# A change to a kernel

A Trainium2 kernel in raw Bass. Each change is traced through the code before it is run; then its result is given, and at the end why.

## The inputs

From the reference program:

~~~python
kernel_name = 'mk_vit_tower_cls_d1_tok_img1024_r4_6f9102'
~~~

The reference program's inputs, by name, type and shape:

~~~text
x: float32 [16, 3, 256, 256]
cls_tok: float32 [1, 1, 256]
L0_tok_scharr: float32 [2, 1, 3, 3]
L0_attn_WQ: float32 [256, 256]
L0_attn_WK: float32 [256, 256]
L0_attn_WV: float32 [256, 256]
L0_ffn_norm_gamma: float32 [256]
L0_ffn_slot_norm_gamma: float32 [256]
L0_ffn_slot_embeds: float32 [8, 128, 256]
L0_ffn_w1: float32 [8, 256, 1024]
L0_ffn_b1: float32 [8, 1024]
L0_ffn_w2: float32 [8, 1024, 256]
L0_ffn_b2: float32 [8, 256]
~~~

## The kernel

This version passes the check below. Parts that the changes do not touch are left out, as marked.

~~~python
import concourse.bass as bass
from concourse import mybir
from contextlib import ExitStack
def vit_tower(
    nc: bass.Bass,
    x: bass.AP,
    cls_tok: bass.AP,
    scharr: bass.AP,
    wq: bass.AP,
    wk: bass.AP,
    wv: bass.AP,
    norm_gamma: bass.AP,
# ... lines 13 to 19 left out
):
# ... lines 21 to 29 left out
    R = x.shape[2] // P
# ... lines 31 to 35 left out
    G = 4
    NG = B // G
    J = DH // P
    IT = 2 * G
    HE = E // 2
# ... lines 41 to 47 left out
    RMS = float(D) ** 0.5
# ... lines 49 to 51 left out
    with ctx:
        def sem(name):
            return ctx.enter_context(nc.semaphore(name))
# ... lines 55 to 87 left out
        edge = keep("edge", [P, G, R, D])
        hres = keep("hres", [P, G, R, D])
# ... lines 90 to 92 left out
        mv1 = keep("mv1", [P, G * R, 2])
        mv1_b = keep("mv1_b", [P, R, 2])
        mv2 = keep("mv2", [P, G * R, 2])
# ... lines 96 to 99 left out
        rstd1 = keep("rstd1", [P, G * R])
        ve2 = keep("ve2", [P, 2, G * R])
        sq2 = keep("sq2", [P, 2, G * R])
        rr2 = keep("rr2", [P, G * R])
        nn2 = keep("nn2", [P, G * R])
        rn2 = keep("rn2", [P, G * R])
        s2 = keep("s2", [P, G * R])
# ... lines 107 to 119 left out
        dtot = keep("dtot", [P, E])
        drinv = keep("drinv", [P, E])
# ... lines 122 to 139 left out
        xhat, xT_hi, xT_lo, g_hi, g_lo, v_hi, v_lo, masked, sm, prob, pT_hi, pT_lo, osum = phase(
            ("xhat", [P, 2, R, D], f32), ("xT_hi", [P, 2, C, NT], f32r), ("xT_lo", [P, 2, C, NT], f32r),
# ... lines 142 to 145 left out
        y, yT_hi, yT_lo, lsb, dT, y_hi, y_lo, d_hi, d3 = phase(
            ("y", [P, 2, R, D], f32), ("yT_hi", [P, C, NQ], f32r), ("yT_lo", [P, C, NQ], f32r),
            ("lsb", [P, 2, R, M], f32), ("dT", [P, E, NQ], f32),
# ... lines 149 to 193 left out
        rstd1_ready = sem("rstd1_ready")
        xhat_ready = sem("xhat_ready")
        xT_ready = sem("xT_ready")
        xT_rounded = sem("xT_rounded")
        xT_split = sem("xT_split")
        g_ready = sem("g_ready")
        g_rounded = sem("g_rounded")
        g_split = sem("g_split")
        v_ready = sem("v_ready")
        v_rounded = sem("v_rounded")
        v_split = sem("v_split")
        scores_ready = sem("scores_ready")
        scores_masked = sem("scores_masked")
        negm_ready = sem("negm_ready")
        prob_ready = sem("prob_ready")
        pT_ready = sem("pT_ready")
        pT_rounded = sem("pT_rounded")
        pT_split = sem("pT_split")
        attn_ready = sem("attn_ready")
        h_ready = sem("h_ready")
# ... lines 214 to 219 stand in the diff
        yT_ready = sem("yT_ready")
        yT_rounded = sem("yT_rounded")
        yT_split = sem("yT_split")
        logits_ready = sem("logits_ready")
        lsb_ready = sem("lsb_ready")
        cneg_ready = sem("cneg_ready")
        cexp_ready = sem("cexp_ready")
# ... lines 227 to 232 stand in the diff
        d_split = sem("d_split")
        dc3_ready = sem("dc3_ready")
        d3_ready = sem("d3_ready")
        d3_copied = sem("d3_copied")
        slots_ready = sem("slots_ready")
        slots_rounded = sem("slots_rounded")
        slots_split = sem("slots_split")
        w1_loaded = [sem(f"w1_loaded{k}") for k in range(2)]
        w2_loaded = [sem(f"w2_loaded{k}") for k in range(2)]
        b2_loaded = sem("b2_loaded")
        w1_rounded = sem("w1_rounded")
        w2_rounded = sem("w2_rounded")
        w1_split = sem("w1_split")
        w2_split = sem("w2_split")
        tile_free = sem("tile_free")
        gelu_done = sem("gelu_done")
        hidden_ready = sem("hidden_ready")
        hT_rounded = sem("hT_rounded")
        hT_split = sem("hT_split")
        eo_summed = sem("eo_summed")
        eo_rounded = sem("eo_rounded")
        eo_split = sem("eo_split")
        crinv_ready = sem("crinv_ready")
        ccls_copied = sem("ccls_copied")
        cT_ready = sem("cT_ready")
        cT_rounded = sem("cT_rounded")
        cT_split = sem("cT_split")
        outT_ready = sem("outT_ready")
        outT_copied = sem("outT_copied")
        fin_ready = sem("fin_ready")
        fin_done = sem("fin_done")
        out_stored = sem("out_stored")
        fcls_ready = sem("fcls_ready")
        fcls_done = sem("fcls_done")
        cls_stored = sem("cls_stored")
        block = ctx.enter_context(nc.Block())
        def apart(eng):
            eng.sem_inc(passed, 1)
        def over_groups(eng, body):
            with eng.Fori(0, NG - 1) as g:
                body(g, False)
            body(NG - 1, True)
        @block.sync
        def _(sp):
            rows = lambda a: a.rearrange("(c p) n -> p c n", p=P)
            pixels = lambda i: x[i].rearrange("c (p r) w -> p c (r w)", p=P)
            sp.dma_start(x_p[:, :, :], pixels(0)).then_inc(pe_x_loaded, 16)
            sp.dma_start(taps[:, :], scharr.rearrange("k a y x -> a (k y x)").to_broadcast([P, 18]))\
              .then_inc(const_loaded, 16)
            sp.dma_start(xrow[:, :, :], pixels(1)).then_inc(x_loaded, 16)
            sp.dma_start(clsrow[:, :], cls_tok[0].to_broadcast([P, D])).then_inc(const_loaded, 16)
            sp.dma_start(wq_n[:, :, :], rows(wq)).then_inc(const_loaded, 16)
            sp.dma_start(wk_n[:, :, :], rows(wk)).then_inc(const_loaded, 16)
            sp.dma_start(wv_n[:, :, :], rows(wv)).then_inc(const_loaded, 16)
            sp.dma_start(sn_n[:, :, :], slot_embeds.rearrange("e s d -> s e d")).then_inc(const_loaded, 16)
            sp.dma_start(b1_n[:, :], b1.rearrange("e (j p) -> (e j) p", p=P)).then_inc(const_loaded, 16)
            with nc.allow_non_contiguous_dma(reason="two columns of 128 scales"):
                sp.dma_start(gam[:, :], norm_gamma.rearrange("(c p) -> p c", p=P)).then_inc(const_loaded, 16)
                sp.dma_start(sgam[:, :], slot_norm_gamma.rearrange("(c p) -> p c", p=P))\
                  .then_inc(const_loaded, 16)
            def load_image(t, i):
                sp.wait_ge(gray_done, t)
                apart(sp)
# ... lines 296 to 303 left out
            def load_w1(g, e, q, w=None):
                n, k = (g * E + e) * (J // 2) + q, q % 2
                sp.wait_ge(w1_split, n + 1)
                apart(sp)
                sp.dma_start(w1_in[:, k, :, :], w1[e if w is None else w].rearrange("(c p) h -> p c h", p=P)
                             [:, :, 2 * q * P:(2 * q + 2) * P]).then_inc(w1_loaded[k], 16)
            def load_w2(g, e, q):
                n, k = (g * E + e) * (J // 2) + q, q % 2
                sp.wait_ge(w2_split, n + 1)
                apart(sp)
                sp.dma_start(w2_in[:, k, :, :], w2[e].rearrange("(j p) d -> p j d", p=P)
                             [:, 2 * q:2 * q + 2, :]).then_inc(w2_loaded[k], 16)
            def load_b2(g, e):
                sp.wait_ge(eo_summed, g * E + e + 1)
                apart(sp)
# ... lines 319 to 325 left out
            def group(g, last):
                def experts(pair, final):
                    t = g * G + 2 + pair
                    for odd in range(2):
                        e = pair * 2 + odd
                        for q in range(J // 2):
# ... lines 332 to 335 left out
                            elif not last:
                                load_w1(g, E, q + 2 - J // 2, 0)
                            load_w2(g, e, q)
                            if not last and not odd and q == 1:
                                sp.wait_ge(slots_split, (g + 1) * IT * C)
                                apart(sp)
                                load_image(t, t + G - 2)
                            if not last and odd and q == 0:
# ... lines 344 to 348 left out
                for b in range(G):
                    sp.wait_ge(fin_done, g * G + b + 1)
                    sp.dma_start(out[g * G + b, 1:1 + NQ, :].rearrange("(p r) d -> p r d", r=R),
                                 hres[:, b, :, :]).then_inc(out_stored, 16)
                sp.wait_ge(fcls_done, g + 1)
                apart(sp)
# ... lines 355 to 357 left out
            over_groups(sp, group)
            sp.wait_ge(out_stored, 16 * B + 1)
            sp.wait_ge(cls_stored, 16 * NG + 1)
        @block.gpsimd
        def _(pool):
            pool.sem_inc(tile_free, RING)
            pool.sem_inc(w1_split, 2)
            pool.sem_inc(w2_split, 2)
            for s in (eo_summed, out_stored, cls_stored):
                pool.sem_inc(s, 1)
            nc.gpsimd.memset(ident[:, :], 0.0).then_inc(pool_setup, 1)
            nc.gpsimd.memset(upper[:, :, :], 0.0).then_inc(pool_setup, 1)
            pool.wait_ge(pool_setup, 2)
            nc.gpsimd.affine_select(out=ident[:, :], in_=ident[:, :], compare_op=ALU.not_equal, fill=1.0,
                                    base=0, pattern=[[-1, P]], channel_multiplier=1).then_inc(masks_ready, 1)
            for r in range(R):
                v = upper[:, r, 0:NQ].rearrange("p (a b) -> p a b", a=R)
                nc.gpsimd.affine_select(out=v, in_=v, compare_op=ALU.is_ge, fill=1.0, base=r,
# ... lines 376 to 382 stand in the diff
                                            w1_hi[:, q, :, :].bitcast(f32), ALU.subtract).then_inc(w1_split, 1)
                def split_w2(e, q):
                    pool.wait_ge(w2_rounded, (g * E + e) * (J // 2) + q + 1)
                    nc.gpsimd.tensor_tensor(w2_lo[:, q % 2, :, :], w2_in[:, q % 2, :, :],
                                            w2_hi[:, q % 2, :, :].bitcast(f32), ALU.subtract)\
                      .then_inc(w2_split, 1)
                for q in range(3):
                    split_w1(0, q)
                split_w2(0, 0)
                with pool.Fori(0, E - 1) as e:
                    split_w1(e, 3)
                    for q in range(3):
                        split_w2(e, q + 1)
                        split_w1(e + 1, q)
                    split_w2(e + 1, 0)
# ... lines 398 to 403 stand in the diff
            def mm3(o, w_hi, w_lo, x_hi, x_lo, first, last, shared=False):
                nc.tensor.matmul(o, w_lo, x_hi, start=first, stop=False, skip_group_check=shared)
                nc.tensor.matmul(o, w_hi, x_lo, start=False, stop=False, skip_group_check=shared)
                return nc.tensor.matmul(o, w_hi, x_hi, start=False, stop=last, skip_group_check=shared)
            def transpose(o, i):
                return nc.tensor.transpose(o, i, ident[0:i.shape[0], 0:i.shape[0]])
            def conv(s, k, r):
                if k == 0 and r == 0:
                    pe.wait_ge(pe_gray_done, s + 1)
                    if s == 0:
                        pe.wait_ge(wmat_ready, 2)
                    else:
                        pe.wait_ge(pe_edge_summed, s)
                for dy in range(3):
                    shift, row = divmod(r + dy - 1, R)
                    for dx in range(3):
                        m = nc.tensor.matmul(acc_bank[k][:, r, :],
                                             wmat[:, 9 * k + 3 * dy + dx, 1 + shift:1 + shift + P],
# ... lines 422 to 490 left out
            def attn_xT(g, b):
                n = g * G + b
                pe.wait_ge(xhat_ready, n + 1)
                if b >= 2:
                    pe.wait_ge(xT_split, n - 1)
                for r in range(R):
                    for c in range(C):
                        m = transpose(bank(b % 2)[:, c * NQ + r * P:c * NQ + (r + 1) * P],
                                      xhat[:, b % 2, r, c * P:(c + 1) * P])
                m.then_inc(xT_ready, 1)
# ... lines 501 to 530 left out
            def attn_pT(g, b):
                n, k = g * G + b, b % 2
                pe.wait_ge(prob_ready, n + 1)
                for r in range(R):
                    for r2 in range(R):
                        m = transpose(bank(6)[:, r2 * NQ + r * P:r2 * NQ + (r + 1) * P],
                                      prob[:, k, r, r2 * P:(r2 + 1) * P])
                m.then_inc(pT_ready, 1)
            def attn_out(g, b):
                n, k = g * G + b, b % 2
                pe.wait_ge(pT_split, n + 1)
                pe.wait_ge(v_split, n + 1)
                if b >= 1:
                    pe.wait_ge(h_ready, n)
                for r in range(R):
                    for r2 in range(R):
                        m = mm3(bank(7)[:, r * D:(r + 1) * D], pT_hi[:, r2, r * P:(r + 1) * P],
                                pT_lo[:, r2, r * P:(r + 1) * P], v_hi[:, k, r2, :], v_lo[:, k, r2, :],
                                r2 == 0, r2 == R - 1)
                m.then_inc(attn_ready, 1)
            def disp_yT(g, b):
                n, i = g * G + b, g * IT + 2 * b
                pe.wait_ge(y_ready, n + 1)
                if b >= 1:
                    pe.wait_ge(lsb_ready, (i - 1) * R + 1)
                for r in range(R):
                    for c in range(C):
                        m = transpose(bank(0)[:, c * NQ + r * P:c * NQ + (r + 1) * P],
                                      y[:, b % 2, r, c * P:(c + 1) * P])
                m.then_inc(yT_ready, 1)
            def disp_logits(g, i):
                pe.wait_ge(yT_split, g * G + i // 2 + 1)
                if i >= 1:
                    pe.wait_ge(lsb_ready, (g * IT + i - 1) * R + R)
                h = slice(i % 2 * HM, (i % 2 + 1) * HM)
                for r in range(R):
                    if i >= 3 and r == 1:
                        pe.wait_ge(d3_copied, g * IT + i - 1)
                    for c in range(C):
                        m = mm3(bank(r), yT_hi[:, c, r * P:(r + 1) * P], yT_lo[:, c, r * P:(r + 1) * P],
                                snT_hi[:, c, h], snT_lo[:, c, h], c == 0, c == C - 1)
                    m.then_inc(logits_ready, 1)
            def disp_lT(g, i):
                pe.wait_ge(lsb_ready, (g * IT + i) * R + R)
                for a in range(HE):
                    if i >= 1 and a % 2 == 0:
                        pe.wait_ge(dT_exp, (g * IT + i - 1) * 2 + a // 2 + 1)
                    e = i % 2 * HE + a
# ... lines 579 to 583 left out
            def disp_dT(g, i):
                if i >= 1:
                    pe.wait_ge(d_split, g * IT + i)
                for a in range(HE):
                    if a % 2 == 0:
                        pe.wait_ge(dT_scaled, (g * IT + i) * 2 + a // 2 + 1)
                    for r in range(R):
                        m = transpose(bank(4 + r)[:, a * P:(a + 1) * P],
                                      dT[:, i % 2 * HE + a, r * P:(r + 1) * P])
# ... lines 593 to 595 left out
                for a in range(HE):
                    m = transpose(bank(1)[0:3, a * P:(a + 1) * P], dc3[:, i % 2 * HE + a, :])
                m.then_inc(d3_ready, 1)
            def disp_slots(g, i):
                b, k = i // 2, i % 2
                pe.wait_ge(y_split, g * G + b + 1)
# ... lines 602 to 675 left out
            def group(g, last):
# ... lines 677 to 717 left out
                apart(pe)
# ... lines 719 to 738 left out
                if not last:
# ... lines 740 to 748 left out
        def _(act):
# ... lines 750 to 754 left out
            def edge_abs(t, b, acc):
                act.wait_ge(conv_done, t + 1)
                nc.scalar.activation(edge[:, b, :, :], acc[0], ACT.Abs)
# ... lines 758 to 761 left out
            def pe_edge_abs(s):
                act.wait_ge(pe_conv_done, s + 1)
                nc.scalar.activation(edge[:, 2 * s, :, :], acc_bank[0], ACT.Abs)
# ... lines 765 to 807 left out
            def attn_front(g, b):
                n, k = g * G + b, b % 2
                act.wait_ge(xT_ready, n + 1)
# ... lines 811 to 835 left out
                m.then_inc(prob_ready, 1)
            def attn_pT(g, b):
                n = g * G + b
                act.wait_ge(pT_ready, n + 1)
                if b >= 1:
                    act.wait_ge(attn_ready, n)
                copy(pT_hi[:, :, :], bank(6).rearrange("p (r n) -> p r n", r=R)).then_inc(pT_rounded, 1)
            def disp_sqrt(g, half):
                act.wait_ge(ve2_ready, g * 2 + half + 1)
                q = slice(half * G * R // 2, (half + 1) * G * R // 2)
                nc.scalar.activation(sq2[:, :, q], ve2[:, :, q], ACT.Sqrt).then_inc(sq2_ready, 1)
            def disp_yT(g, b):
                n = g * G + b
                act.wait_ge(yT_ready, n + 1)
                if b >= 1:
                    act.wait_ge(logits_ready, (g * IT + 2 * b) * R)
                else:
                    act.wait_ge(scores_ready, (g + 1) * G)
                copy(yT_hi[:, :, :], bank(0).rearrange("p (c n) -> p c n", c=C)).then_inc(yT_rounded, 1)
            def disp_y(g, b):
                n, k = g * G + b, b % 2
                act.wait_ge(y_ready, n + 1)
                if b >= 2:
                    act.wait_ge(slots_ready, (g * IT + 2 * b - 2) * C)
                copy(y_hi[:, k, :, :], y[:, k, :, :]).then_inc(y_rounded, 1)
            def disp_lsb(g, i):
                b = i // 2
                if b >= 2:
                    act.wait_ge(lT_ready, (g * IT + i - 3) * 2)
                    act.wait_ge(cexp_ready, (g * G + b - 1) * R)
                if b == 1:
                    act.wait_ge(attn_ready, (g + 1) * G)
                for r in range(R):
                    act.wait_ge(logits_ready, (g * IT + i) * R + r + 1)
                    copy(lsb[:, b % 2, r, i % 2 * HM:(i % 2 + 1) * HM], bank(r)).then_inc(lsb_ready, 1)
            def disp_cexp(g, b):
                n = g * G + b
                for r in range(R):
                    act.wait_ge(cneg_ready, n * R + r + 1)
                    nc.scalar.activation(cexp[:, b, r, :], lsb[:, b % 2, r, :], ACT.Exp,
                                         bias=cneg[:, r:r + 1],
                                         accum_out=csum[:, b * R + r:b * R + r + 1]).then_inc(cexp_ready, 1)
            def disp_exp(g, i):
# ... lines 879 to 882 left out
                for q in range(2):
                    act.wait_ge(tneg_ready, (g * IT + i) * 2 + q + 1)
                    e0 = i % 2 * HE + 2 * q
                    for a in range(2):
                        nc.scalar.activation(dT[:, e0 + a, :], bank(2 + q)[:, a * NQ:(a + 1) * NQ], ACT.Exp,
                                             bias=tneg[:, e0 + a:e0 + a + 1],
                                             accum_out=dsum[:, e0 + a:e0 + a + 1])
                    nc.scalar.activation(ecls[:, e0:e0 + 2], tdl[:, e0:e0 + 2], ACT.Exp).then_inc(dT_exp, 1)
# ... lines 891 to 899 left out
            def slot_view(t, i, c):
                e = slice(i % 2 * HE, (i % 2 + 1) * HE)
# ... lines 902 to 945 left out
            def group(g, last):
# ... lines 947 to 966 left out
                disp_y(g, 0)
# ... lines 968 to 971 left out
                for i in range(IT):
# ... lines 973 to 987 left out
                    if i % 2 == 0 and i // 2 + 1 < G:
                        disp_y(g, i // 2 + 1)
                    if i % 2 == 0 and i >= 2:
                        disp_cexp(g, i // 2)
                    if i == IT - 3:
                        act.wait_ge(y_split, (g + 1) * G)
# ... lines 994 to 1002 left out
                def experts(pair, final):
                    for odd in range(2):
                        e = pair * 2 + odd
                        for j in range(2, J + 2):
# ... lines 1007 to 1010 left out
                            if j == 2 and not odd and not last:
# ... lines 1012 to 1014 left out
                            if j == 7 and odd and not last:
# ... lines 1016 to 1024 left out
                for b in range(G):
                    if b < G - 1:
                        comb_cT(g, b + 1)
                    if b == 0 and not last:
                        root1(g + 1)
                    comb_oT(g, b)
                if not last:
# ... lines 1032 to 1035 left out
        def _(dve):
            STT = nc.vector.scalar_tensor_tensor
            f = lambda t: t.bitcast(f32)
            def lo(o, value, hi):
                return nc.vector.tensor_tensor(o, value, f(hi), ALU.subtract)
# ... lines 1041 to 1048 left out
            def gray_sum(o, first, px, link):
                link(STT(first, px[:, 1, :].rearrange("p (r w) -> p r w", r=R), GRAY_W[1], first,
                         ALU.mult, ALU.add))
                return STT(o, px[:, 2, :].rearrange("p (r w) -> p r w", r=R), GRAY_W[2], first,
                           ALU.mult, ALU.add)
# ... lines 1054 to 1060 left out
            def conv_tap(t, tap, accs, link):
# ... lines 1062 to 1066 left out
                for k, acc in enumerate(accs):
                    w = taps[:, 9 * k + tap:9 * k + tap + 1]
                    if tap == 0:
                        m = nc.vector.tensor_scalar(acc, src, w, None, ALU.mult)
                    else:
                        m = STT(acc, src, w, acc, ALU.mult, ALU.add)
# ... lines 1073 to 1076 left out
            def edge_sum(t, b, acc, link):
                dve.wait_ge(abs_done, t + 1)
                e = edge[:, b, :, :]
                link(nc.vector.tensor_tensor(e, acc[1], e, ALU.add))
            def pe_edge_sum(s, link):
                dve.wait_ge(pe_abs_done, s + 1)
                e = edge[:, 2 * s, :, :]
                nc.vector.tensor_tensor(e, acc_bank[1], e, ALU.add).then_inc(pe_edge_summed, 1)
                dve.wait_ge(pe_edge_summed, s + 1)
            def edge_stats(b, link):
                for r in range(R):
                    link(nc.vector.bn_stats(st1[:, r, :], edge[:, b, r, :]))
                apart(dve)
# ... lines 1090 to 1092 left out
                nc.vector.tensor_copy(mv1[:, bass.ds(b * R, R), :], mv1_b[:, :, :]).then_inc(edge_done, 1)
# ... lines 1094 to 1104 left out
            link(nc.vector.tensor_scalar(taps[:, :], taps[:, :], 0.5, None, ALU.mult))
# ... lines 1106 to 1108 left out
            nc.vector.tensor_tensor(
                wmat[:, :, :], wide_id[:, :].rearrange("p (a n) -> p a n", a=1).to_broadcast([P, 18, P + 2]),
                taps[:, :].rearrange("p (a b) -> p a b", b=1).to_broadcast([P, 18, P + 2]), ALU.mult)\
# ... lines 1112 to 1115 left out
            link(nc.vector.tensor_tensor(gg[:, :], gam[:, :], sgam[:, :], ALU.mult))
# ... lines 1117 to 1121 left out
            link(nc.vector.reciprocal(srin[:, :], snorm[:, :]))
            for e in range(E):
                m = nc.vector.tensor_scalar(sn_n[:, e, :], sn_n[:, e, :], srin[:, e:e + 1], RMS, ALU.mult, ALU.mult)
            m.then_inc(dve_setup, 1)
            dve.wait_ge(act_setup, 3)
            link(nc.vector.reciprocal(csc[:, 0:1], csq[:, 0:1]))
            nc.vector.tensor_scalar(xc[:, :], clsrow[:, :], cmv[:, 0, 0:1], csc[:, 0:1], ALU.subtract, ALU.mult)\
# ... lines 1129 to 1135 left out
            for c in range(C):
                dve.wait_ge(act_setup, 6 + c)
                m = STT(snT_lo[:, c, :], bank(2 + 2 * c, 2), gg[:, c:c + 1], f(snT_hi[:, c, :]),
                        ALU.mult, ALU.subtract)
# ... lines 1140 to 1156 left out
            link(nc.vector.reciprocal(cf[:, 1:2], cf[:, 0:1]))
            link(nc.vector.tensor_tensor(cf[:, 2:3], cf[:, 0:1], cf[:, 1:2], ALU.mult))
            link(STT(hcls_b[:, :], vcls_b[:, :], cf[:, 2:3], clsrow[:, :], ALU.mult, ALU.add))
# ... lines 1160 to 1162 left out
            nc.vector.tensor_scalar(cve[:, 3:4], cmv[:, 1, 1:2], float(D), None, ALU.mult).then_inc(halo_zero, 1)
# ... lines 1164 to 1166 left out
            link(nc.vector.reciprocal(csc[:, 2:3], csq[:, 2:3]))
            link(nc.vector.tensor_tensor(csc[:, 3:4], csc[:, 2:3], csq[:, 3:4], ALU.mult))
            link(nc.vector.tensor_scalar(csc[:, 4:5], csc[:, 3:4], 1e-12, None, ALU.max))
            link(nc.vector.reciprocal(csc[:, 5:6], csc[:, 4:5]))
            link(STT(csc[:, 6:7], csc[:, 5:6], RMS, csc[:, 2:3], ALU.mult, ALU.mult))
            nc.vector.tensor_scalar(yc[:, :], hcls_b[:, :], cmv[:, 1, 0:1], csc[:, 6:7], ALU.subtract, ALU.mult)\
# ... lines 1173 to 1181 left out
            dve.wait_ge(pe_setup, 7)
            lcls = bank(2)[:, 0:2 * E].rearrange("p (e k) -> p e k", k=2)[:, :, 0]
            nc.vector.tensor_copy(lclsT[:, :], lcls)
            nc.vector.tensor_scalar(nlclsT[:, :], lcls, -1.0, None, ALU.mult)
            link(nc.vector.reduce_max(cmax[:, :], bank(4, 2), axis=AX.X))
            nc.vector.tensor_scalar(cnegm[:, :], cmax[:, :], -1.0, None, ALU.mult).then_inc(dve_setup, 1)
            dve.wait_ge(act_setup, 13)
            nc.vector.reciprocal(rcls[:, :], csumc[:, :])
            dve.wait_ge(act_setup, 16)
            lo(ccls_lo[:, :, 0], cexpT[:, :], ccls_hi[:, :, 0]).then_inc(dve_setup, 1)
            dve.wait_ge(dve_setup, 9)
            SETUP_LINKS = link.n
            edge_sum(0, 1, acc_sbuf[0], tokens)
            edge_stats(1, tokens)
            for tap in range(7, 9):
                conv_tap(1, tap, acc_sbuf[1], tokens)
            pe_edge_sum(1, tokens)
            edge_stats(2, tokens)
# ... lines 1200 to 1215 stand in the diff
                lo(xT_lo[:, k, :, 0:NQ], bank(k).rearrange("p (c n) -> p c n", c=C), xT_hi[:, k, :, 0:NQ])\
                    .then_inc(xT_split, 1)
            def attn_g(g, b):
                dve.wait_ge(g_rounded, g * G + b + 1)
                STT(g_lo[:, :, :], bank(2).rearrange("p (c n) -> p c n", c=C), SCALE, f(g_hi[:, :, :]),
                    ALU.mult, ALU.subtract).then_inc(g_split, 1)
            def attn_v(g, b):
                k = b % 2
                dve.wait_ge(v_rounded, g * G + b + 1)
                lo(v_lo[:, k, :, :], bank(3).rearrange("p (r n) -> p r n", r=R), v_hi[:, k, :, :])\
                    .then_inc(v_split, 1)
            def attn_mask(g, b, link):
                n = g * G + b
                dve.wait_ge(scores_ready, n + 1)
                s = bank(4, 2).rearrange("p (r n) -> p r n", r=R)[:, :, 0:NT]
                link(STT(masked[:, :, :], s, 0.0, upper[:, :, :], ALU.is_equal, ALU.max))
                if b >= 1:
                    dve.wait_ge(prob_ready, n)
                STT(sm[:, :, :], masked[:, :, :], -BIG, s, ALU.mult, ALU.add).then_inc(scores_masked, 1)
                dve.wait_ge(scores_masked, n + 1)
                link(nc.vector.reduce_max(mx[:, :], sm[:, :, :], axis=AX.X))
                nc.vector.tensor_scalar(negm[:, :], mx[:, :], -1.0, BIG / 10, ALU.mult, ALU.min)\
# ... lines 1238 to 1241 left out
            def attn_res(g, b, link):
                n, k = g * G + b, b % 2
                if b == 0:
                    dve.wait_ge(out_stored, 16 * G * g + 1)
                dve.wait_ge(prob_ready, n + 1)
                link(nc.vector.reciprocal(arinv[:, :], asum[:, k, :]))
                dve.wait_ge(attn_ready, n + 1)
                for r in range(R):
                    m = STT(osum[:, r, :], vcls_b[:, :], prob[:, k, r, NQ:NQ + 1], bank(7)[:, r * D:(r + 1) * D],
                            ALU.mult, ALU.add)
                link(m)
                for r in range(R):
                    m = STT(hres[:, b, r, :], osum[:, r, :], arinv[:, r:r + 1], edge[:, b, r, :],
                            ALU.mult, ALU.add)
                m.then_inc(h_ready, 1)
                dve.wait_ge(h_ready, n + 1)
                for r in range(R):
                    m = nc.vector.bn_stats(st2[:, r, :], hres[:, b, r, :])
                link(m)
                apart(dve)
# ... lines 1262 to 1268 stand in the diff
                link(nc.vector.reciprocal(rr2[:, q], sq2[:, 0, q]))
# ... lines 1270 to 1276 stand in the diff
                nc.vector.tensor_scalar(ve2[:, 1, q], mv2[:, q, 1], float(D), None, ALU.mult)\
# ... lines 1278 to 1288 stand in the diff
                                                ALU.subtract, ALU.mult)
                m.then_inc(y_ready, 1)
            def disp_split_y(g, b):
                n, k = g * G + b, b % 2
                dve.wait_ge(y_rounded, n + 1)
                lo(y_lo[:, k, :, :], y[:, k, :, :], y_hi[:, k, :, :]).then_inc(y_split, 1)
            def disp_yT(g, b):
# ... lines 1296 to 1304 stand in the diff
                    link(nc.vector.reduce_max(cmx[:, r:r + 1], lsb[:, b % 2, r, :], axis=AX.X))
                    nc.vector.tensor_scalar(cneg[:, r:r + 1], cmx[:, r:r + 1], -1.0, None, ALU.mult)\
                      .then_inc(cneg_ready, 1)
            def disp_maxT(g, i, link):
                for q in range(2):
                    e0 = i % 2 * HE + 2 * q
                    e = slice(e0, e0 + 2)
                    dve.wait_ge(lT_ready, (g * IT + i) * 2 + q + 1)
                    link(nc.vector.reduce_max(tmx[:, e], bank(2 + q).rearrange("p (e n) -> p e n", e=2),
# ... lines 1314 to 1332 stand in the diff
                nc.vector.tensor_copy(dc3[:, s, 1], f(dclsh[:, s]))
                lo(dc3[:, s, 2], dcls[:, s], dclsh[:, s]).then_inc(dc3_ready, 1)
            def disp_d(g, i):
                dve.wait_ge(d_rounded, g * IT + i + 1)
                lo(d_lo[:, i % 2, :, :], bank(4, 2).rearrange("p (r n) -> p r n", r=R), d_hi[:, i % 2, :, :])\
                    .then_inc(d_split, 1)
            def slot_view(t, i, c):
                e = slice(i % 2 * HE, (i % 2 + 1) * HE)
                return t[:, e, c * W + i // 2 * P:c * W + (i // 2 + 1) * P]
            def disp_slots(g, i):
                for c in range(C):
                    dve.wait_ge(slots_rounded, (g * IT + i) * C + c + 1)
                    STT(slot_view(slot_lo, i, c), bank(6 + c).rearrange("p (e m) -> p e m", m=P),
                        gam[:, c:c + 1], f(slot_view(slot_hi, i, c)), ALU.mult, ALU.subtract)\
                        .then_inc(slots_split, 1)
            def split_hidden(g, e, j):
                dve.wait_ge(hT_rounded, (g * E + e) * J + j + 1)
                lo(hT_lo[:, j % RING, :], bank(j % RING), hT_hi[:, j % RING, :]).then_inc(hT_split, 1)
# ... lines 1351 to 1361 left out
                                        ALU.add).then_inc(eo_summed, 1)
            def expert_lo(g, e):
                dve.wait_ge(eo_rounded, g * E + e + 1)
                lo(slot_lo[:, e, :], eo_f[:, :], slot_hi[:, e, :]).then_inc(eo_split, 1)
            def comb_cT(g, b, ks=range(E // 2)):
                n = g * G + b
                for k in ks:
                    dve.wait_ge(cT_rounded, n * E // 2 + k + 1)
                    lo(cT_lo[b % 2][:, 2 * k:2 * k + 2, 0:NQ], bank(k).rearrange("p (e n) -> p e n", e=2),
                       cT_hi[b % 2][:, 2 * k:2 * k + 2, 0:NQ]).then_inc(cT_split, 1)
            def comb_cls(k):
                nc.vector.tensor_copy(cT_hi[k][:, :, NQ:NT], ccls_hi[:, :, :])
                nc.vector.tensor_copy(cT_lo[k][:, :, NQ:NT], ccls_lo[:, :, :]).then_inc(ccls_copied, 1)
            def comb_fin(g, b):
                n = g * G + b
                dve.wait_ge(fin_ready, n + 1)
                for r in range(R):
                    q = b * R + r
# ... lines 1380 to 1386 stand in the diff
                    nc.vector.tensor_copy(xT_hi[:, k, :, NQ:NT], xcls_hi[:, :, :])
# ... lines 1388 to 1404 stand in the diff
                    attn_mask(g, b, link)
                    if b < G - 1:
# ... lines 1407 to 1412 stand in the diff
                        attn_res(g, b - 1, link)
                    if b == G - 2:
                        disp_vars(g, 0)
                    if b < G - 1:
# ... lines 1417 to 1456 stand in the diff
                    link = Link(token_link, TOKEN_LINKS + (t - 2) * T_LINKS)
                    for odd in range(2):
                        e = pair * 2 + odd
                        for j in range(2, J + 2):
                            if j < J:
                                split_hidden(g, e, j)
                            elif not (final and odd):
                                split_hidden(g, e + 1, j - J)
                            if j in (3, 5):
                                round_w2(g, e, j // 2 + 1)
                            if j == 7 and not (final and odd):
                                round_w2(g, e + 1, 0)
                            step = odd * J + j - 2
                            if last:
                                continue
                            if step == 1:
                                gray_rest(t, acc_bank, link)
                            if 4 <= step < 13:
# ... lines 1475 to 1484 left out
                            comb_cT(g, 0, [E // 2 - 1])
                        if not (final and odd):
                            round_w2(g, e + 1, 1)
                        expert_lo(g, e)
                    assert last or link.n == T_LINKS
                round_w2(g, 0, 0)
                split_hidden(g, 0, 0)
                split_hidden(g, 0, 1)
                round_w2(g, 0, 1)
                if not last:
                    nc.vector.memset(gray[:, :, :], 0.0).then_inc(halo_zero, 1)
                with dve.Fori(0, E // 2 - 1) as pair:
                    experts(pair, False)
                experts(E // 2 - 1, True)
                comb_cls(1)
                nc.vector.reciprocal(crinv[:, :], csum[:, :]).then_inc(crinv_ready, 1)
                dve.wait_ge(crinv_ready, g + 1)
                for b in range(G):
# ... lines 1503 to 1509 stand in the diff
                    attn_front(g + 1, 0)
                    attn_front(g + 1, 1)
                comb_fin(g, G - 1)
                dve.wait_ge(fcls_ready, g + 1)
                dve.wait_ge(cls_stored, 16 * g + 1)
                STT(fcls[:, :], ps[0:G, 512 * 7:512 * 7 + D], rcls[0:G, :], hcls_b[0:G, :], ALU.mult, ALU.add)\
                    .then_inc(fcls_done, 1)
            over_groups(dve, group)
_INS = ['x', 'cls_tok', 'L0_tok_scharr', 'L0_attn_WQ', 'L0_attn_WK', 'L0_attn_WV', 'L0_ffn_norm_gamma',
        'L0_ffn_slot_norm_gamma', 'L0_ffn_slot_embeds', 'L0_ffn_w1', 'L0_ffn_b1', 'L0_ffn_w2', 'L0_ffn_b2']
_OUTS = [((16, 257, 256), 'float32')]
def kernel(**inputs):
    import numpy as _np
    import concourse.bacc as _bacc
    from concourse import mybir as _mybir
    from concourse.bass_utils import run_bass_kernel_spmd as _run
    nc = _bacc.Bacc("TRN2", target_bir_lowering=False, num_devices=1)
    arrays, args = {}, []
# ... lines 1528 to 1538 left out
~~~

## The check

Each version is built for the chip and then run in the instruction-level simulator with its race detector on. The run must end, and the outputs must be finite and agree with the reference within bounds. A version can fail by a data race, a semaphore race, a deadlock, NaN or inf, wrong values, a read of memory that it has not written, or a refusal by the build. The simulator fills memory that was never written with NaN and refuses most reads of bytes that still belong to an earlier tile.

## Change 1, to the kernel above

~~~diff
--- before.py
+++ after.py
@@ -214,6 +214,7 @@
         ve2_ready = sem("ve2_ready")
         sq2_ready = sem("sq2_ready")
         disp_link = sem("disp_link")
+        s2_ready = sem("s2_ready")
         y_ready = sem("y_ready")
         y_rounded = sem("y_rounded")
         y_split = sem("y_split")
@@ -227,6 +228,7 @@
         lT_ready = sem("lT_ready")
         tneg_ready = sem("tneg_ready")
         dT_exp = sem("dT_exp")
+        drinv_ready = sem("drinv_ready")
         dT_scaled = sem("dT_scaled")
         d_ready = sem("d_ready")
         d_rounded = sem("d_rounded")
@@ -376,7 +378,54 @@
                                         pattern=[[-1, R], [-R, P]], channel_multiplier=R)\
                   .then_inc(masks_ready, 1)
                 nc.gpsimd.memset(upper[:, r, NT - 1:NT], 1.0).then_inc(masks_ready, 1)
+            def attn_xhat(g, b):
+                n = g * G + b
+                if b < 2:
+                    pool.wait_ge(rstd1_ready, g + 1)
+                else:
+                    pool.wait_ge(xT_ready, n - 1)
+                apart(pool)
+                for r in range(R):
+                    q = b * R + r
+                    m = nc.gpsimd.tensor_scalar(xhat[:, b % 2, r, :], edge[:, b, r, :], mv1[:, q, 0:1],
+                                                rstd1[:, q:q + 1], ALU.subtract, ALU.mult)
+                m.then_inc(xhat_ready, 1)
+            def disp_y(g, b):
+                n, k = g * G + b, b % 2
+                pool.wait_ge(s2_ready, g * 2 + b // 2 + 1)
+                apart(pool)
+                if b >= 2:
+                    pool.wait_ge(yT_ready, n - 1)
+                    apart(pool)
+                    pool.wait_ge(y_split, n - 1)
+                else:
+                    pool.wait_ge(xT_ready, (g + 1) * G)
+                apart(pool)
+                for r in range(R):
+                    q = b * R + r
+                    m = nc.gpsimd.tensor_scalar(y[:, k, r, :], hres[:, b, r, :], mv2[:, q, 0:1], s2[:, q:q + 1],
+                                                ALU.subtract, ALU.mult)
+                m.then_inc(y_ready, 1)
+            def disp_scale(g, i):
+                for q in range(2):
+                    pool.wait_ge(drinv_ready, (g * IT + i) * 2 + q + 1)
+                    apart(pool)
+                    for a in range(2):
+                        e = i % 2 * HE + 2 * q + a
+                        m = nc.gpsimd.tensor_scalar(dT[:, e, :], dT[:, e, :], drinv[:, e:e + 1], None, ALU.mult)
+                    m.then_inc(dT_scaled, 1)
+            attn_xhat(0, 0)
+            attn_xhat(0, 1)
             def group(g, last):
+                attn_xhat(g, 2)
+                attn_xhat(g, 3)
+                disp_y(g, 1)
+                for i in range(IT):
+                    disp_scale(g, i)
+                    if i == 2:
+                        disp_y(g, 2)
+                    if i == 3:
+                        disp_y(g, 3)
                 def split_w1(e, q):
                     pool.wait_ge(w1_rounded, (g * E + e) * (J // 2) + q + 1)
                     nc.gpsimd.tensor_tensor(w1_lo[:, q, :, :], w1_in[:, q % 2, :, :],
@@ -398,6 +447,9 @@
                 split_w1(E - 1, 3)
                 for q in range(1, J // 2):
                     split_w2(E - 1, q)
+                if not last:
+                    attn_xhat(g + 1, 0)
+                    attn_xhat(g + 1, 1)
             over_groups(pool, group)
         @block.tensor
         def _(pe):
@@ -1200,16 +1252,7 @@
             edge_sum(1, 3, acc_sbuf[1], tokens)
             edge_stats(3, tokens)
             TOKEN_LINKS = tokens.n
-            A_LINKS = 29
-            def attn_xhat(g, b, link):
-                n = g * G + b
-                if b >= 2:
-                    dve.wait_ge(xT_ready, n - 1)
-                for r in range(R):
-                    q = b * R + r
-                    m = nc.vector.tensor_scalar(xhat[:, b % 2, r, :], edge[:, b, r, :], mv1[:, q, 0:1],
-                                                rstd1[:, q:q + 1], ALU.subtract, ALU.mult)
-                m.then_inc(xhat_ready, 1)
+            A_LINKS = 28
             def attn_front(g, b):
                 n, k = g * G + b, b % 2
                 dve.wait_ge(xT_rounded, n + 1)
@@ -1262,7 +1305,7 @@
                 for r in range(R):
                     m = nc.vector.bn_aggr(mv2[:, b * R + r, :], st2[:, r, :])
                 link(m)
-            L_LINKS = 93
+            L_LINKS = 76
             def disp_norm(g, half, link):
                 q = slice(half * G * R // 2, (half + 1) * G * R // 2)
                 dve.wait_ge(sq2_ready, g * 2 + half + 1)
@@ -1270,7 +1313,7 @@
                 link(nc.vector.tensor_tensor(nn2[:, q], rr2[:, q], sq2[:, 1, q], ALU.mult))
                 link(nc.vector.tensor_scalar(nn2[:, q], nn2[:, q], 1e-12, None, ALU.max))
                 link(nc.vector.reciprocal(rn2[:, q], nn2[:, q]))
-                link(STT(s2[:, q], rn2[:, q], RMS, rr2[:, q], ALU.mult, ALU.mult))
+                STT(s2[:, q], rn2[:, q], RMS, rr2[:, q], ALU.mult, ALU.mult).then_inc(s2_ready, 1)
             def disp_vars(g, half):
                 q = slice(half * G * R // 2, (half + 1) * G * R // 2)
                 nc.vector.tensor_scalar(ve2[:, 0, q], mv2[:, q, 1], EPS, None, ALU.add)
@@ -1278,11 +1321,7 @@
                   .then_inc(ve2_ready, 1)
             def disp_y(g, b):
                 n, k = g * G + b, b % 2
-                if b >= 2:
-                    dve.wait_ge(yT_ready, n - 1)
-                    dve.wait_ge(y_split, n - 1)
-                else:
-                    dve.wait_ge(xT_ready, (g + 1) * G)
+                dve.wait_ge(xT_ready, (g + 1) * G)
                 for r in range(R):
                     q = b * R + r
                     m = nc.vector.tensor_scalar(y[:, k, r, :], hres[:, b, r, :], mv2[:, q, 0:1], s2[:, q:q + 1],
@@ -1296,9 +1335,9 @@
                 dve.wait_ge(yT_rounded, g * G + b + 1)
                 lo(yT_lo[:, :, :], bank(0).rearrange("p (c n) -> p c n", c=C), yT_hi[:, :, :])\
                     .then_inc(yT_split, 1)
-            def disp_max(g, b, link):
+            def disp_max(g, b, link, rs=range(R)):
                 n = g * G + b
-                for r in range(R):
+                for r in rs:
                     dve.wait_ge(lsb_ready, (g * IT + 2 * b + 1) * R + r + 1)
                     if b >= 1:
                         dve.wait_ge(cexp_ready, n * R)
@@ -1314,19 +1353,17 @@
                                               axis=AX.X))
                     link(STT(tneg[:, e], tmx[:, e], -1.0, nlclsT[:, e], ALU.mult, ALU.min))
                     nc.vector.tensor_tensor(tdl[:, e], lclsT[:, e], tneg[:, e], ALU.add).then_inc(tneg_ready, 1)
-            def disp_scale(g, i, link):
+            def disp_rinv(g, i, link):
                 for q in range(2):
                     e0 = i % 2 * HE + 2 * q
                     s = slice(e0, e0 + 2)
                     dve.wait_ge(dT_exp, (g * IT + i) * 2 + q + 1)
                     link(nc.vector.tensor_tensor(dtot[:, s], dsum[:, s], ecls[:, s], ALU.add))
-                    link(nc.vector.reciprocal(drinv[:, s], dtot[:, s]))
-                    for e in (e0, e0 + 1):
-                        m = nc.vector.tensor_scalar(dT[:, e, :], dT[:, e, :], drinv[:, e:e + 1], None, ALU.mult)
-                    m.then_inc(dT_scaled, 1)
+                    nc.vector.reciprocal(drinv[:, s], dtot[:, s]).then_inc(drinv_ready, 1)
                 s = slice(i % 2 * HE, (i % 2 + 1) * HE)
                 if i >= 2:
                     dve.wait_ge(d3_ready, g * IT + i - 1)
+                dve.wait_ge(drinv_ready, (g * IT + i) * 2 + 2)
                 link(nc.vector.tensor_tensor(dcls[:, s], ecls[:, s], drinv[:, s], ALU.mult))
                 link(nc.vector.tensor_copy(dclsh[:, s], dcls[:, s]))
                 nc.vector.tensor_copy(dc3[:, s, 0], f(dclsh[:, s]))
@@ -1380,7 +1417,7 @@
                     m = STT(hres[:, b, r, :], bank(6)[:, r * D:(r + 1) * D], crinv[:, q:q + 1], hres[:, b, r, :],
                             ALU.mult, ALU.add)
                 m.then_inc(fin_done, 1)
-            def first_tokens(g, link):
+            def first_tokens(g):
                 dve.wait_ge(edge_done, (g + 1) * G)
                 nc.vector.tensor_scalar(ve1[:, :], mv1[:, :, 1], EPS, None, ALU.add).then_inc(ve1_ready, 1)
                 for k in range(2):
@@ -1388,17 +1425,13 @@
                     nc.vector.tensor_copy(xT_lo[:, k, :, NQ:NT], xcls_lo[:, :, :])
                 dve.wait_ge(sd1_ready, g + 1)
                 nc.vector.reciprocal(rstd1[:, :], sd1[:, :]).then_inc(rstd1_ready, 1)
-                dve.wait_ge(rstd1_ready, g + 1)
-                attn_xhat(g, 0, link)
-                attn_xhat(g, 1, link)
-            first_tokens(0, None)
+            first_tokens(0)
             attn_front(0, 0)
             attn_front(0, 1)
             def group(g, last):
                 link = Link(attn_link, g * A_LINKS)
                 attn_g(g, 0)
                 attn_v(g, 0)
-                attn_xhat(g, 2, link)
                 for b in range(G):
                     if b >= 1:
                         attn_pT(g, b - 1)
@@ -1407,6 +1440,7 @@
                         attn_g(g, b + 1)
                     else:
                         disp_norm(g, 0, link)
+                        dve.wait_ge(s2_ready, g * 2 + 1)
                         disp_y(g, 0)
                         disp_yT(g, 0)
                     if b >= 1:
@@ -1417,40 +1451,35 @@
                         attn_v(g, b + 1)
                     if b < G - 2:
                         attn_front(g, b + 2)
-                    if b < G - 3:
-                        attn_xhat(g, b + 3, link)
                 attn_pT(g, G - 1)
-                disp_y(g, 1)
                 attn_res(g, G - 1, link)
                 disp_vars(g, 1)
                 assert link.n == A_LINKS
                 link = Link(disp_link, SETUP_LINKS + g * L_LINKS)
                 disp_maxT(g, 0, link)
                 disp_yT(g, 1)
-                disp_scale(g, 0, link)
+                disp_rinv(g, 0, link)
                 disp_split_y(g, 0)
                 disp_maxT(g, 1, link)
                 disp_d(g, 0)
                 disp_max(g, 0, link)
-                disp_scale(g, 1, link)
+                disp_rinv(g, 1, link)
                 for i in range(IT):
                     if i == 1:
                         disp_norm(g, 1, link)
-                        disp_y(g, 2)
                     if i % 2 and i // 2 + 1 < G:
                         disp_split_y(g, i // 2 + 1)
                     disp_slots(g, i)
                     if i % 2 and i + 3 < IT:
                         disp_yT(g, (i + 3) // 2)
+                    if i + 2 < IT:
+                        disp_maxT(g, i + 2, link)
                     if i + 1 < IT:
                         disp_d(g, i + 1)
                     if i + 2 < IT:
-                        disp_maxT(g, i + 2, link)
-                        disp_scale(g, i + 2, link)
-                    if i == IT - 2 or i % 2 and i // 2 + 2 < G:
-                        disp_max(g, i // 2 + i % 2, link)
-                    if i % 2 == 0 and 2 <= i // 2 + 2 < G and i // 2 + 2 > 2:
-                        disp_y(g, i // 2 + 2)
+                        disp_rinv(g, i + 2, link)
+                    if i + 1 < IT and i > 0:
+                        disp_max(g, (i + 1) // 2, link, [1 - i % 2])
                 assert link.n == L_LINKS
                 def experts(pair, final):
                     t = g * G + 2 + pair
@@ -1503,7 +1532,7 @@
                     if b < G - 1:
                         comb_cT(g, b + 1)
                     if b == 0 and not last:
-                        first_tokens(g + 1, None)
+                        first_tokens(g + 1)
                     if b >= 1:
                         comb_fin(g, b - 1)
                 if not last:
~~~

### Trace

1. The hunks, in order.
 - New semaphores `s2_ready` and `drinv_ready`.
 - Pool gains `attn_xhat`, `disp_y` and `disp_scale`. They write `xhat`, `y[:, k]` and `dT`, and increment `xhat_ready`, `y_ready` and `dT_scaled`. Pool's prologue runs xhat 0 and 1, the group head runs xhat 2 and 3, y(1), the scales, y(2) and y(3), and the group tail runs xhat(g+1, 0/1).
 - DVE loses `attn_xhat`; `A_LINKS` goes 29 to 28.
 - `L_LINKS` goes 93 to 76; the last op of `disp_norm` increments `s2_ready` in place of a link.
 - DVE `disp_y` keeps only the `xT_ready` wait and is called for b=0 only.
 - `disp_max` takes `rs`.
 - `disp_scale` becomes `disp_rinv`, incrementing `drinv_ready`.
 - `first_tokens` drops its `rstd1_ready` wait and its xhat calls.
 - The loop over `i` is reordered and `disp_max` is split by row.

2. Link counts. `disp_norm` had 5 links and has 4. It runs once under `attn_link`, so 29 - 1 = 28. Under `disp_link` it also runs once (-1), and `disp_rinv` drops one link per q: 2 x 8 = 16. 93 - 17 = 76. Both constants agree with the asserts.

3. Operands. Pool's new `tensor_scalar` ops read `edge`, `mv1`, `rstd1`, `hres`, `mv2`, `s2`, `dT` and `drinv`, all SBUF tiles from `keep` or `phase`. None touches PSUM, so the rule that GpSimd cannot reach PSUM is kept. The pointer scalars are [P, 1] columns.

4. xhat on Pool. For g=0, b=0 and 1 wait `rstd1_ready >= 1`, incremented by DVE's `reciprocal(rstd1)`. That follows `sd1_ready`, ACT's product from `ve1`, after `edge_done`, so `mv1` and `edge` are written. b=2 waits `xT_ready >= n-1 = 1`, so the transpose of xhat(0) has finished with slot 0. b=3 waits for 2, slot 1. All `xhat_ready` increments come from Pool, in order b=0..3. The tail xhat(g+1, 0) waits `rstd1_ready >= g+2`, which DVE raises in the combine loop at b=0, without needing anything from Pool's tail. This closes.

5. dT scaling. `disp_rinv(i)` increments `drinv_ready` at (g*8+i)*2+q+1; Pool waits that exact value, writes two `dT` rows and increments `dT_scaled` once per q, the same total as before. Every increment of each is from one engine. ACT's reuse of `dT` at i+2 is guarded in left-out lines 879-882, so it is undecided here. DVE's own read of `drinv` for `dcls` is guarded by `dve.wait_ge(drinv_ready, (g * IT + i) * 2 + 2)`.

6. `disp_max` by row, R=2. Before the loop: b=0, rows 0 and 1. i=1: b=1, [0]; i=2: b=1, [1]; i=3: b=2, [0]; i=4: b=2, [1]; i=5: b=3, [0]; i=6: b=3, [1]. `cneg_ready` receives 8 increments in order. Could ACT's `disp_cexp(g, 1)` at i=2 hang on row 1, which DVE issues after `disp_rinv(g, 4)`? That depends on whether ACT runs `disp_exp(g, 4)` earlier than its cexp, and lines 973-987 are left out. No finding can rest there.

7. y(2) and y(3) on Pool. y(2) follows scale(2), which needs rinv(2) from DVE's i=0. It waits `s2_ready >= 2g+2`, raised by `disp_norm(g, 1)` at the start of DVE's i=1; `yT_ready >= 4g+1`; and `y_split >= 4g+1`, raised by `disp_split_y(g, 0)` before the loop. DVE's `disp_yT(g, 2)` at i=1 comes after that norm, so no cycle forms. y(3) waits `yT_ready >= 4g+2` and `y_split >= 4g+2`; `disp_split_y(g, 1)` is at i=1, before `disp_rinv(g, 3)`. The slot reuse is covered.

8. y(0) and y(1). Previously DVE wrote y(0) in the b=3 trip and y(1) later on the same queue, so `y_ready` reached 4g+1 by y(0) and 4g+2 by y(1). Now y(0) stays on DVE: `dve.wait_ge(s2_ready, g * 2 + 1)`, then `dve.wait_ge(xT_ready, (g + 1) * G)`, then two ops and `m.then_inc(y_ready, 1)`. y(1) is on Pool: `pool.wait_ge(s2_ready, g * 2 + b // 2 + 1)`, for b=1 also 2g+1, then `pool.wait_ge(xT_ready, (g + 1) * G)`, two ops and `m.then_inc(y_ready, 1)`.

9. Does anything order the two increments? With g=0, both engines wait `s2_ready >= 1` and `xT_ready >= 4`. Pool waits on neither `y_ready`, `yT_ready` nor `y_split` for b=1, since those two stand under `if b >= 2`. `apart(pool)` only does `sem_inc(passed, 1)`; it waits for nothing. Pool's earlier queue is xhat(3), which precedes `xT_ready = 4`, so it adds no edge after y(0). DVE does not wait for Pool's y(1) before its y(0) either. The engines run independently, as the Trainium skill's architecture overview states, so the increments are concurrent.

10. Who consumes them? PE `disp_yT(g, 0)`: `pe.wait_ge(y_ready, n + 1)`, value 1 at g=0, then transposes `y[:, 0]`. ACT `disp_y(g, 0)`: `act.wait_ge(y_ready, n + 1)`, value 1, then copies `y[:, 0]`. Either DVE's or Pool's increment satisfies value 1. If Pool's lands first, PE reads `y[:, 0]` while DVE may still be writing. The skill puts a GpSimd two-input elementwise op near twice VectorE's time, so DVE would often win, but no wait enforces it. The wait for 2 needs both increments and is sound. The ambiguity recurs at 4g+1 in every group.

11. Other doubly owned semaphores. `xhat_ready`, `dT_scaled`, `s2_ready` and `drinv_ready` each have one incrementing engine in the printed code. `y_ready` alone is split. y(2) against y(0) is ordered through `y_split >= 4g+1`, and the next group's y(0) comes long after y(3) through PE's transposes.

12. Weighing. The `y_ready` fault is present on every schedule as an unordered pair of increments that one threshold wait can take, with a data race on `y[:, 0]` as its consequence. The unseen ACT order leaves a smaller chance of deadlock. Since the first doubtful event is the wait at 4g+1, met in the first group, the forecast is a semaphore race on `y_ready`.

Verdict before the run: it fails with a semaphore race (chance of passing: 7 in 100).

### Result

The version failed with a semaphore race.

~~~text
SemaphoreRace: PE (I-1592) waits for semaphore $152 y_ready >= 1, which can be met by DVE (I-6768) (incremented it to 1) and also by Pool (I-745) (incremented it to 2): on hardware the wait may pass after either.
~~~

## Trying a fix

Steps 8 to 10 found this: PE (I-1592) waits for `y_ready` >= 1, and DVE's y(0) or Pool's y(1) can supply it. Pool's increment must follow DVE's; a wait in the branch only y(1) takes does that for PE and ACT alike, in every group.

~~~diff
--- before.py
+++ after.py
@@ -400,4 +400,6 @@
                     pool.wait_ge(y_split, n - 1)
                 else:
+                    pool.wait_ge(y_ready, n)
+                    apart(pool)
                     pool.wait_ge(xT_ready, (g + 1) * G)
                 apart(pool)
~~~

For b=1, `n` is 4g+1, the count DVE's y(0) brings. Pool's increment then follows the one that PE and ACT count. DVE reaches y(0) needing only Pool's xhat 0 to 3, queued earlier, so the new wait closes no cycle. Link counts and increment totals on `y_ready` stay. The remaining risk is the reordered `disp_maxT` and split `disp_max` against left-out PE and ACT orders, which this failure may have hidden. Chance of passing: 80 in 100.

The patched version passed the check.

The run confirms that the added wait removes the race and opens no deadlock in the simulator; the patched version was not run on a chip. The patch cures the fault, since Pool's increment now follows the DVE increment that PE and ACT count. It gives up the overlap of DVE's y(0) with Pool's y(1). The forecast's worry about `disp_maxT` and `disp_max` was a guess at left-out lines and did not come true. The try's "needing only Pool's xhat 0 to 3" is too narrow: in later groups DVE also needs Pool's work of the earlier groups, which is queued before the new wait as well. That no cycle forms rests in part on PE and ACT lines that are left out, and the run bears it out.

## Why change 1 failed

The deciding rule comes from the message: a wait must not be satisfiable by either of two unordered increments. An increment that the wait does not count is safe when it is ordered after the counted ones or after the wait itself. Before the change DVE's queue held both, y(0) first. The Trainium skill's architecture overview says engines run in parallel, ordered only by semaphores, so a chip could transpose `y[:, 0]` before DVE has written it (not run).

The trace in hindsight. The forecast of the trace was right, and by the right cause: steps 8 and 9 hold, and so does step 10 in what it says of the waits.

Step 10 misapplies a figure: "a GpSimd two-input elementwise op near twice VectorE's time". The op is `tensor_scalar` with one tensor input, which the Trainium skill's page "GPSIMD Engine Reference" calls roughly line-rate, so that ratio does not support "DVE would often win".

Step 11, "`y_ready` alone is split", holds for the names it lists but not kernel-wide: `eo_summed` is incremented by Pool's prologue and by DVE.

Steps 5 and 6 left the reuse of `dT` and ACT's order open on left-out lines. The patched version keeps the `disp_rinv` and `disp_max` order and the `dT` split, and it passed, so the simulator found neither a deadlock nor a race there.

To carry over. When a change moves some of the producers of one counting semaphore to another engine, check for each wait that every increment it does not count is ordered after the increments it counts or after the wait itself; a wait that needs all the increments from both engines is sound in either order. Otherwise add such an order, or give each engine its own semaphore and recount the waits.
